# A change to a kernel

A Trainium2 kernel in raw Bass for eight cores. Each change is traced through the code before it is run; then its result is given, and at the end why.

## The inputs

The reference program's inputs, by name, type and shape, before any split over the cores:

~~~text
x: float32 [128, 64, 512]
cond_2048: float32 [128, 512]
L0_cond_coupling: float32 [512, 512]
L0_cond_bias: float32 [512]
L1_cond_W_emb: float32 [512, 1024]
L1_cond_b_emb: float32 [1024]
L1_cond_g_norm: float32 [512]
L1_cond_W_qkv: float32 [512, 1536]
L1_cond_g_q: float32 [32]
L1_cond_g_k: float32 [32]
L1_cond_W_out: float32 [512, 512]
~~~

## The kernel

This version passes the check below. Parts that the changes do not touch are left out, as marked.

~~~python
from contextlib import ExitStack
import numpy as np
import concourse.bass as bass
from concourse import mybir
F32 = mybir.dt.float32
F32R = mybir.dt.float32r
F16 = mybir.dt.float16
I32 = mybir.dt.int32
ALU = mybir.AluOpType
ACT = mybir.ActivationFunctionType
AX = mybir.AxisListType
CORES = 8
P = 128
DT, EPSILON, ALPHA, BETA, CLAMP = 0.01, 0.08, 0.7, 0.8, 20.0
HEADS, EPS = 16, 1e-6
STAGES = 4
P_SHIFT = ALPHA / BETA
def rk4_weights():
    q1, q2, q3, q4, p, drive = np.eye(6)
    half = 0.5 * DT
# ... lines 21 to 26 left out
    base = [
# ... lines 28 to 34 left out
def fhn_attention_program():
    B, T, N = 16, 64, 512
    C = N // P
    CB = C * B
    HALF = CB // 2
    D = N // HEADS
    HG = P // D
    G = HEADS // HG
    HP = HEADS // 2
    TT = P // B
    TILES = T // TT
# ... lines 46 to 52 left out
    STEP, BASE, PNEXT = rk4_weights()
    Q1, Q2, Q3, Q4, PP, DR = range(6)
    STEP_IN = [STEP[3], STEP[0], STEP[1], STEP[2]]
    GAIN = [[float(BASE[s][i] * STEP_IN[i] / STEP[s]) for i in range(4)] for s in range(4)]
    PGAIN = [float(BASE[s][PP] / STEP[s]) for s in range(4)]
    QTOP = [float(PNEXT[i] * STEP_IN[i]) for i in range(4)]
    PTOP = float(PNEXT[PP])
# ... lines 60 to 77 left out
    out = nc.dram_tensor("out", (B, T, N), F32, kind="ExternalOutput").ap()
    x1_scratch = nc.dram_tensor("x1_scratch", (B, T, N), F32, kind="Internal").ap()
    v_scratch = nc.dram_tensor("v_scratch", (B, 2, T, N), F32, kind="Internal").ap()
    with ExitStack() as ctx:
        def sb(name, shape, dt=F32):
            return ctx.enter_context(nc.sbuf_tensor(name, shape, dt))
        def sem(name):
# ... lines 85 to 96 stand in the diff
        ps_S = psum[:, 2:4, :].rearrange("p a n -> p (a n)")
        ps_PT = psum[:, 4:6, :].rearrange("p a n -> p (a n)")
        ident = sb("ident", [P, P])
        ident_16 = sb("ident_16", [P, P], F16)
        ones = sb("ones", [P, P])
        minus_half = sb("minus_half", [P, 1])
        coup_f32 = sb("coup_f32", [P, C, N])
        coup_hi = sb("coup_hi", [P, C, N], F16)
        coup_lo = sb("coup_lo", [P, C, N], F16)
# ... lines 106 to 122 left out
        scale = sb("scale", [P, 1])
        unscale = sb("unscale", [P, 1])
        q_scale = sb("q_scale", [P, STAGES])
        sq_scale = sb("sq_scale", [P, STAGES])
        q_limit = sb("q_limit", [P, 2])
        p_limit = sb("p_limit", [P, 2])
# ... lines 129 to 135 stand in the diff
        tanh_first = sb("tanh_first", [P, C, B], F16)
# ... lines 137 to 152 stand in the diff
        x1_tile = [sb(f"x1_tile{k}", [P, C, B, TT]) for k in range(2)]
        x1_sq = sb("x1_sq", [P, C, P])
        x1_sq_sum = sb("x1_sq_sum", [P, P])
        mean_sq = sb("mean_sq", [P, 1])
# ... lines 157 to 161 left out
        x1_row = sb("x1_row", [P, N])
# ... lines 163 to 192 left out
        cond_in, cols_in, wemb_in, wqkv_in, wout_in, gcols_in = (
            sem(n) for n in ("cond_in", "cols_in", "wemb_in", "wqkv_in", "wout_in", "gcols_in"))
        x_in = [sem(f"x_in{k}") for k in range(XCH)]
        ident_zero, ident_ready, ones_ready, half_ready, zeros_ready = (
            sem(n) for n in ("ident_zero", "ident_ready", "ones_ready", "half_ready", "zeros_ready"))
        max_ready1, maxT_ready, row_max_ready, max_spread, scale_step, scale_ready, scalars_ready = (
            sem(n) for n in ("max_ready1", "maxT_ready", "row_max_ready", "max_spread", "scale_step", "scale_ready",
                             "scalars_ready"))
        coup_hi_ready, coup_lo_ready, bias_ready = sem("coup_hi_ready"), sem("coup_lo_ready"), sem("bias_ready")
        emb_done, emb_step, emb_ready = sem("emb_done"), sem("emb_step"), sem("emb_ready")
        wqkv_hi_ready, wqkv_lo_ready = sem("wqkv_hi_ready"), sem("wqkv_lo_ready")
        wout_hi_ready, wout_lo_ready = sem("wout_hi_ready"), sem("wout_lo_ready")
# ... lines 205 to 219 stand in the diff
        x1_turned, x1_row_ready, qkv_done, shift_rows_ready = (
            sem(n) for n in ("x1_turned", "x1_row_ready", "qkv_done", "shift_rows_ready"))
        qk_scaled, v_scaled, qk_row_ready, v_row_ready = (
            sem(n) for n in ("qk_scaled", "v_scaled", "qk_row_ready", "v_row_ready"))
        x1_stored, v_stored = sem("x1_stored"), sem("v_stored")
        qk_sq_ready, qk_sum_ready, head_eps_ready, head_rms_ready, qk_normed = (
            sem(n) for n in ("qk_sq_ready", "qk_sum_ready", "head_eps_ready", "head_rms_ready", "qk_normed"))
        qk_turned, QT_ready, KT_ready = sem("qk_turned"), sem("QT_ready"), sem("KT_ready")
        v_loaded, x1_loaded, y_stored = (
            [sem(f"{n}{k}") for k in range(2)] for n in ("v_loaded", "x1_loaded", "y_stored"))
        KT_diag_act, KT_diag_dve, S_ready, max_ready, shifted_ready, probs_ready = (
            sem(n) for n in ("KT_diag_act", "KT_diag_dve", "S_ready", "max_ready", "shifted_ready", "probs_ready"))
        sum_ready, rcp_ready, PT_ready, PT_copied, O_ready, o_ready, oT_ready = (
            sem(n) for n in ("sum_ready", "rcp_ready", "PT_ready", "PT_copied", "O_ready", "o_ready", "oT_ready"))
        oT_hi_ready, oT_lo_ready, Y_ready, Y_copied, resid_ready, y_ready = (
            sem(n) for n in ("oT_hi_ready", "oT_lo_ready", "Y_ready", "Y_copied", "resid_ready", "y_ready"))
        def x_wait(eng, t):
            eng.wait_ge(x_in[t * XCH // T], 16)
        def tanh_of(n):
            return tanh_f32[n % 2] if n % STAGES else tanh_step[n // STAGES % 2]
# ... lines 240 to 247 stand in the diff
            return x1_tile[tile % 2][:, :, :, :].rearrange("p c b t -> p c (b t)")
        def by_step(a):
            return a.rearrange("p (b t) -> p b t", t=TT)
        def to_steps(a):
            return a.unsqueeze(2).to_broadcast([P, B, TT])
        def one_in_two(a, e):
# ... lines 254 to 268 stand in the diff
        PART_PIECES = C * N // PIECE
        WQKV_AT, WOUT_AT = 5, 66
        GAINS_AT, DIAG_ZERO_AT = [54, 55], [169, 173]
        WQKV_LO_AT = [7 + k for k in range(len(QKV_PIECES))]
# ... lines 273 to 328 left out
        def _(pe):
            def background(slot):
                if EMB_AT <= slot < EMB_AT + 2 * C * C // EMB_PER_SLOT:
                    if slot == EMB_AT:
                        pe.wait_ge(wemb_in, 16)
                    for j in range(EMB_PER_SLOT):
                        chunk, k = divmod((slot - EMB_AT) * EMB_PER_SLOT + j, C)
                        to = (ps_shift, ps_gain)[chunk // C][:, chunk % C, :]
                        chunk = (chunk + C) % (2 * C)
                        mm = pe.matmul(to, wemb_f32[:, k, chunk * P:(chunk + 1) * P], cond_sb[:, k, :],
                                       start=(k == 0), stop=(k == C - 1))
                        if k == C - 1:
                            mm.then_inc(emb_done, 1)
                for tile, i in [(-1, slot - SHIFT_AT + QKV_AT)] + at(slot):
                    if tile >= 0 and i in SUMSQ_AT:
                        sum_squares(tile, [c for c in range(C) if SUMSQ_AT[c] == i])
                    if tile >= 0 and i == TURN_AT:
# ... lines 346 to 366 stand in the diff
                for g in groups:
                    if g == 0:
# ... lines 369 to 376 stand in the diff
            def project(run, lo, hi):
                tile = run - 1
                for j in range(lo // 2, (hi + 1) // 2):
                    part, r = divmod(j, PRODUCTS)
                    n0, n1 = (max(lo, 2 * j) - 2 * j) * N // 2, (min(hi, 2 * j + 2) - 2 * j) * N // 2
                    x_hi, x_lo = xg_hi[run % 2], xg_lo[run % 2]
                    a, w = ((x_hi, wqkv_hi), (x_hi, wqkv_lo), (x_lo, wqkv_hi))[r // C]
                    c = r % C
                    first = part == (1 if tile == LAST else 0)
                    if first and r < C:
                        pe.wait_ge(xg_hi_ready, C * run + c + 1)
                    if first and r >= 2 * C:
                        pe.wait_ge(xg_lo_ready, C * run + c + 1)
                    if r == 0:
                        if run == 0:
                            pe.wait_ge((emb_ready, emb_step, emb_step)[part], 1)
                            pe.wait_ge(wqkv_hi_ready, PART_PIECES * (part + 1))
                        elif run == 1:
# ... lines 395 to 419 stand in the diff
                    products(coup_hi, tanh_first, range(C), range(C), anew=True)
                    pe.wait_ge(ident_16_ready, 1)
                    sum_issued(tanh_first, anew=True)
                    pe.wait_ge(coup_lo_ready, C)
# ... lines 424 to 438 stand in the diff
            pe.wait_ge(row_max_ready, 1)
            pe.wait_ge(ones_ready, 1)
            pe.matmul(psum[:, 7, 0:1], ones[0:1, :], max_row[0:1, P:P + 1], start=True, stop=True).then_inc(max_spread, 1)
            for n in range(INST):
                couple(n)
                background(n)
            for slot in range(INST, INST + LASTS):
                background(slot)
# ... lines 447 to 453 stand in the diff
            project(LAST + 1, 4 * PRODUCTS, 6 * PRODUCTS)
            turn_qk(LAST, 1, range(G), ps_qkv[1])
            turn_qk(LAST, 0, range(G // 2), ps_qkv[0])
            pe.wait_ge(KT_ready, 2 * TILES)
            turn_qk(LAST, 0, range(G // 2, G), ps_qkv[1])
            def scores(i):
                pe.wait_ge(QT_ready, 2 * TILES)
                pe.wait_ge(KT_diag_act, i + 1)
                pe.wait_ge(KT_diag_dve, i + 1)
                for g in range(G):
                    if i and g % (G // 2) == 0:
                        pe.wait_ge(shifted_ready, 2 * i - 1 + g // (G // 2))
                    for b in range(2):
                        mm = pe.matmul(ps_S[b * T:(b + 1) * T, g * HG * T:(g + 1) * HG * T],
# ... lines 468 to 471 left out
            def transpose_probs(i):
                pe.wait_ge(probs_ready, 2 * i + 2)
                for hp in range(HP):
                    mm = pe.transpose(ps_PT[:, hp * P:(hp + 1) * P],
                                      probs[:, 2 * hp:2 * hp + 2, :].rearrange("p h k -> p (h k)"), ident[:, :])
                mm.then_inc(PT_ready, 1)
            def attend(i):
# ... lines 479 to 482 left out
                for hp in range(HP):
                    for b in range(2):
                        mm = pe.matmul(ps_O[i % 2][b * T:(b + 1) * T, hp * 2 * D:(hp + 1) * 2 * D],
# ... lines 486 to 488 left out
            def transpose_o(i):
# ... lines 490 to 492 left out
                for c in range(C):
                    mm = pe.transpose(ps_oT[:, c * P:(c + 1) * P], o_row[:, c * P:(c + 1) * P], ident[:, :])
                mm.then_inc(oT_ready, 1)
            def project_out(i, groups):
                for j in groups:
# ... lines 498 to 504 left out
                    for c in range(C):
                        mm = pe.matmul(ps_Y, a[:, c, :], w[:, c, :], start=(j == 0 and c == 0), stop=(j == 2 and c == C - 1))
# ... lines 507 to 527 left out
        def _(act):
            to_q = [act.alloc_register(f"to_q{s}") for s in range(STAGES)]
            to_sq = [act.alloc_register(f"to_sq{s}") for s in range(STAGES)]
            def background(slot):
                if WQKV_AT <= slot < WQKV_AT + len(QKV_PIECES):
                    c, j = QKV_PIECES[slot - WQKV_AT]
                    cols = slice(j * PIECE, (j + 1) * PIECE)
# ... lines 535 to 537 left out
                if WOUT_AT <= slot < WOUT_AT + len(OUT_PIECES):
                    c, j = OUT_PIECES[slot - WOUT_AT]
                    cols = slice(j * PIECE, (j + 1) * PIECE)
# ... lines 541 to 546 left out
                if slot in SHIFT_COPY_AT:
                    j = SHIFT_COPY_AT.index(slot)
                    part, half = divmod(j, 2)
                    act.wait_ge(qkv_done, part + 1)
                    act.activation(shift_rows[:, j * PIECE:(j + 1) * PIECE], ps_qkv[part][:, half * PIECE:(half + 1) * PIECE],
                                   ACT.Copy).then_inc(shift_rows_ready, 1)
                for tile, i in at(slot):
                    for c in (c for c in range(C) if SQ_AT[c] == i):
                        act.wait_ge(x1_ready, TT * (tile + 1))
                        if tile:
                            act.wait_ge(sumsq_ready, tile)
                        act.activation(x1_sq[:, c, :], x1_flat(tile)[:, c, :], ACT.Square).then_inc(x1_sq_ready, 1)
                    for c in (c for c in range(C) if HI_AT[c] == i):
                        split_xg(tile, c)
                    if i in ROW_AT:
                        copy_x1_row(tile, ROW_AT.index(i))
# ... lines 563 to 571 stand in the diff
                        act.wait_ge(rms_col_ready, tile + 1)
                        if tile:
                            act.wait_ge(qk_turned, 2 * tile)
                        act.activation(qk_row[:, j * PIECE:(j + 1) * PIECE], ps_qkv[part][:, half * PIECE:(half + 1) * PIECE],
                                       ACT.Copy, scale=rms_col[:, 0:1]).then_inc(qk_scaled, 1)
                    if i in V_COPY_AT:
                        e = V_COPY_AT.index(i)
# ... lines 579 to 590 left out
            def keep_qk(tile, part, bank, halves=range(2)):
                steps = slice(tile * TT, (tile + 1) * TT)
                act.wait_ge(qk_turned, 2 * tile + (part if tile < LAST else 1 - part) + 1)
                if tile == 0:
                    act.wait_ge(gqk_ready, 1)
                    act.wait_ge(wqkv_lo_ready, len(QKV_PIECES))
                for k in halves:
                    turned = bank[:, k * PIECE:(k + 1) * PIECE].rearrange("p (g b t) -> p g b t", g=G // 2, t=TT)
                    for g in range(G // 2):
                        if part == 0:
                            o = act.activation(QT_parts[k][:, g, :, steps], turned[:, g, :, :], ACT.Copy, scale=gqk_col[:, 0:1])
                        else:
                            o = act.activation(KT[:, k * G // 2 + g, :, steps], turned[:, g, :, :], ACT.Copy)
                    o.then_inc((QT_ready, KT_ready)[part], 1)
            def split_xg(tile, c):
                act.wait_ge(xg_ready, C * tile + c + 1)
                if tile:
                    act.wait_ge(qkv_done, 3 * tile)
                act.activation(xg_hi[(tile + 1) % 2][:, c, :], xg[:, c, :], ACT.Copy).then_inc(xg_hi_ready, 1)
            def copy_x1_row(tile, half):
                cols = slice(half * PIECE, (half + 1) * PIECE)
# ... lines 612 to 628 stand in the diff
                    act.wait_ge(moved_ready, t - 1)
                for h in range(2):
                    half = slice(h * HALF, (h + 1) * HALF)
                    act.wait_ge(input_ready, 2 * n + h + 1)
                    act.activation(tanh_of(n)[:, half], stage_in(n)[:, half], ACT.Tanh, scale=to_q[s]).then_inc(tanh_f32_ready, 1)
            act.wait_ge(scale_ready, 1)
            for c in range(C):
                act.activation(coup_hi[:, c, :], coup_f32[:, c, :], ACT.Copy, scale=scale[:, 0:1]).then_inc(coup_hi_ready, 1)
            act.wait_ge(scalars_ready, 1)
            for n in range(INST):
                t, s = divmod(n, STAGES)
                if t == 0:
# ... lines 641 to 651 stand in the diff
                    act.wait_ge(zeros_ready, 3)
                    act.wait_ge(KT_ready, 2 * TILES)
                if i >= 2:
                    act.wait_ge(S_ready, 2 * i - 2)
                for h in range(HG // 2):
                    r = slice(h * D, (h + 1) * D)
                    o = act.activation(KT_diag[i % 2][r, :, :, h, :], KT[r, :, 2 * i:2 * i + 2, :], ACT.Copy)
                o.then_inc(KT_diag_act, 1)
            act.wait_ge(sumsq_ready, LAST)
            act.wait_ge(x1_ready, T)
# ... lines 662 to 713 left out
        @block.vector
        def _(dve):
            stt = dve.scalar_tensor_tensor
            def mean_square(tile):
# ... lines 718 to 724 stand in the diff
                if tile:
                    dve.wait_ge(head_eps_ready, 4 * (tile - 1) + j + 1)
                dve.tensor_reduce(head_sum[:, heads], qk_sq[:, j % 2, :].rearrange("p (h d) -> p h d", d=D), AX.X, ALU.add).then_inc(qk_sum_ready, 1)
            def background(slot):
                if slot in GS_AT:
                    scale_and_shift(GS_AT.index(slot))
                if slot in GAINS_AT:
                    head_gains(GAINS_AT.index(slot))
                for tile, i in at(slot):
                    if i == MEAN_AT:
                        mean_square(tile)
                    for j in (j for j in range(4) if HEAD_SUM_AT[j] == i):
                        sum_heads(tile, j)
# ... lines 738 to 752 left out
            def last_tile():
# ... lines 754 to 768 left out
                for k, part in enumerate((1, 0)):
                    cols = slice(part * N, (part + 1) * N)
# ... lines 771 to 791 left out
            def scale_and_shift(step):
                cols = lambda a: a.unsqueeze(2).to_broadcast([P, C, B])
# ... lines 794 to 799 left out
                else:
                    dve.wait_ge(emb_step, 1)
                    stt(gs[:, :, :], gs[:, :, :], 1.0, cols(g_norm_col[:, :]), ALU.add, ALU.mult).then_inc(emb_ready, 1)
            def head_gains(step):
                if step == 0:
                    dve.wait_ge(gcols_in, 16 * 2 * HG)
                    dve.tensor_tensor(gqk_col[:, :], gq_col[:, :], gk_col[:, :], ALU.mult).then_inc(gqk_step, 1)
                else:
                    dve.wait_ge(gqk_step, 1)
                    dve.tensor_scalar(gqk_col[:, :], gqk_col[:, :], float(D) * float(D) ** -0.5, None, ALU.mult).then_inc(gqk_ready, 1)
            def gather(n, h):
# ... lines 811 to 840 stand in the diff
                if n == 0:
# ... lines 842 to 913 stand in the diff
                tanh_change(n, 1)
                find_own(n)
                add_to_p(t, 3)
                find_known(n)
                clip_p(t)
            def find_scale():
# ... lines 920 to 934 left out
                then(dve.tensor_copy(exponent[:, :], psum[:, 7, 0:1]))
                then(dve.tensor_scalar(bits(exponent), bits(exponent), 0xFF * one, None, ALU.bitwise_and))
                then(dve.tensor_scalar(bits(exponent), bits(exponent), float((127 - 30) * one), float((127 + 50) * one), ALU.max, ALU.min))
                dve.tensor_scalar(bits(scale), bits(exponent), -1.0, float((127 + 14 + 127) * one), ALU.mult, ALU.add).then_inc(scale_ready, 1)
                then(dve.tensor_scalar(bits(unscale), bits(exponent), float(-14 * one), None, ALU.add))
                dve.wait_ge(scale_ready, 1)
                dve.wait_ge(cond_in, 16)
                flat = cond_sb[:, :, :].rearrange("p c b -> p (c b)")
# ... lines 943 to 948 stand in the diff
                    dve.wait_ge(coup_hi_ready, c + 1)
                    stt(coup_lo[:, c, :], coup_f32[:, c, :], scale[:, 0:1], coup_hi[:, c, :], ALU.mult, ALU.subtract).then_inc(coup_lo_ready, 1)
            find_scale()
            for n in range(INST):
                (stage0, stage1, stage2, stage3)[n % STAGES](n // STAGES)
                gather(n, 0)
                gather(n, 1)
            clip_q(T)
            add_x1(T - 1)
            for slot in range(INST, INST + LASTS):
# ... lines 959 to 986 left out
            def split_oT(i):
                dve.wait_ge(oT_hi_ready, i + 1)
                flat = "p c n -> p (c n)"
# ... lines 990 to 1022 left out
        def _(pool):
# ... lines 1024 to 1029 left out
            def add_drive0(t):
                pool.wait_ge(drive_ready, t + 1)
                pool.wait_ge(p_ready, t + 1)
                pool.tensor_tensor(pd_part[:, 0, :], drive[:, :], p_state[:, :], ALU.subtract).then_inc(pd_ready, 1)
            def find_moved(t):
                pool.wait_ge(tanh_f32_ready, 2 * STAGES * t + 2)
                if t >= 2:
                    pool.wait_ge(moved_used, t - 1)
                pool.tensor_tensor(tanh_moved[:, :, :].rearrange("p c b -> p (c b)"), tanh_step[t % 2][:, :],
                                   tanh_step[(t - 1) % 2][:, :], ALU.subtract).then_inc(moved_ready, 1)
            def add_drive(t):
# ... lines 1041 to 1049 stand in the diff
                pool.tensor_scalar(head_eps[:, h], head_sum[:, h], D * EPS, None, ALU.add).then_inc(head_eps_ready, pieces)
                pool.wait_ge(head_eps_ready, done + pieces)
                if done >= 4:
                    pool.wait_ge(qk_normed, done - 4 + pieces)
                pool.tensor_tensor(head_rms[:, h], head_eps[:, h], minus_half[:, 0:1].to_broadcast([P, heads]), ALU.pow).then_inc(head_rms_ready, pieces)
# ... lines 1055 to 1067 left out
            def background(slot):
                for hi, lo, f32, pieces, slots, hi_ready, lo_ready in (
                        (wqkv_hi, wqkv_lo, wqkv_f32, QKV_PIECES, WQKV_LO_AT, wqkv_hi_ready, wqkv_lo_ready),
                        (wout_hi, wout_lo, wout_f32, OUT_PIECES, WOUT_LO_AT, wout_hi_ready, wout_lo_ready)):
                    for k in (k for k in range(len(pieces)) if slots[k] == slot):
                        c, j = pieces[k]
                        cols = slice(j * PIECE, (j + 1) * PIECE)
# ... lines 1075 to 1086 left out
                for tile, i in at(slot):
# ... lines 1088 to 1101 left out
                    for j in (j for j in range(4) if QK_ADD_AT[j] == i):
                        cols = slice(j * PIECE, (j + 1) * PIECE)
# ... lines 1104 to 1137 left out
            pool.affine_select(out=ident[:, :], in_=ident[:, :], compare_op=ALU.not_equal, fill=1.0,
                               base=0, pattern=[[-1, P]], channel_multiplier=1).then_inc(ident_ready, 1)
# ... lines 1140 to 1179 left out
def kernel(x, cond_2048, L0_cond_coupling, L0_cond_bias, L1_cond_W_emb, L1_cond_b_emb, L1_cond_g_norm,
# ... lines 1181 to 1194 left out
    for core in range(CORES):
        own = slice(core * b, (core + 1) * b)
# ... lines 1197 to 1203 left out
~~~

## The check

Each version is built for the chip and then run in the instruction-level simulator with its race detector on. The run must end, and the outputs must be finite and agree with the reference within bounds. A version can fail by a data race, a semaphore race, a deadlock, NaN or inf, wrong values, a read of memory that it has not written, or a refusal by the build. The simulator fills memory that was never written with NaN and refuses most reads of bytes that still belong to an earlier tile. The race detector takes semaphore waits and drains, with what follows from them, as order. Queue order serves between TensorE's matmuls and transposes, except in the row-tile case below; on another engine it does not order a compute instruction's write after an earlier compute instruction's read, whatever the distance. It also counts as data races, when nothing orders them, two engines on one PSUM bank and 32-partition quadrant, reads included; two matmuls from different row tiles of one tiling mode into one bank and quadrant; and two Pool instructions in which different Q7 cores both read or both write the same 16 partitions, the cores being counted from each operand's start partition. A wait on an engine's compute instruction covers its earlier compute instructions. Most reads of SBUF or PSUM bytes last written under another tensor's name are refused, padding included.

## Change 1, to the kernel above

~~~diff
--- before.py
+++ after.py
@@ -85,12 +85,15 @@
             return ctx.enter_context(nc.semaphore(name))
         psum = ctx.enter_context(nc.psum_tensor("psum", [P, 8, 512], F32))
         ps_couple = [psum[:, 2 * h, 0:HALF] for h in range(2)]
-        ps_issued = psum[:, 1, 0:CB]
-        ps_turn = psum[:, 3, :]
+        ps_issued = psum[:, 4, 0:CB]
+        ps_sq = psum[:, 3, 0:CB]
+        ps_own_use = psum[:, 1, :].rearrange("p (k x) -> p k x", x=CB)
+        q1, p_sum, own0 = (ps_own_use[:, k, :] for k in range(3))
+        base = ps_own_use[:, 3:3 + STAGES, :]
         def ps_chunk(chunk):
             return psum[:, 2 * (chunk // 2), (chunk % 2) * B:(chunk % 2 + 1) * B]
-        ps_tile = psum[:, 4, :]
-        ps_sumsq = psum[:, 4, 0:1]
+        ps_tile = [psum[:, 4 if tile == TILES - 1 else 6, :] for tile in range(TILES)]
+        ps_sumsq = [a[:, 0:1] for a in ps_tile]
         ps_qkv = [psum[:, 5 + n, :] for n in range(3)]
         ps_shift, ps_gain = (psum[:, 5 + n, 0:CB].rearrange("p (c b) -> p c b", b=B) for n in range(2))
         ps_O, ps_oT, ps_Y = [psum[:, 0, :], psum[:, 6, :]], psum[:, 1, :], psum[:, 7, :]
@@ -129,7 +132,6 @@
         x_all = sb("x_all", [P, T, CB])
         cond_sb = sb("cond_sb", [P, C, B])
         q_first = sb("q_first", [P, CB])
-        q1 = sb("q1", [P, CB])
         stage_out = [sb(f"stage_out{s}", [P, CB]) for s in range(STAGES)]
         tanh_step = [sb(f"tanh_step{k}", [P, CB]) for k in range(2)]
         tanh_f32 = [sb(f"tanh_f32{k}", [P, CB]) for k in range(2)]
@@ -137,16 +139,15 @@
         tanh_moved = sb("tanh_moved", [P, C, B], F16)
         tanh_delta = sb("tanh_delta", [P, C, B], F16)
         p_state = sb("p_state", [P, CB])
-        p_sum = sb("p_sum", [P, CB])
-        q_sq = sb("q_sq", [P, CB])
         x_scaled = sb("x_scaled", [P, CB])
         drive = sb("drive", [P, CB])
         sq_limit = sb("sq_limit", [P, 1])
         p_part = sb("p_part", [P, STAGES, CB])
         pd_part = sb("pd_part", [P, STAGES, CB])
-        q1_part = sb("q1_part", [P, STAGES, CB])
-        base = sb("base", [P, STAGES, CB])
         own = sb("own", [P, CB])
+        q1_copy = sb("q1_copy", [P, CB])
+        base0 = sb("base0", [P, CB])
+        p_first = sb("p_first", [P, CB])
         known = [sb(f"known{k}", [P, CB]) for k in range(2)]
         gs = sb("gs", [P, C, B])
         shift = sb("shift", [P, C, B])
@@ -205,15 +206,13 @@
         gqk_ready, gqk_step = sem("gqk_ready"), sem("gqk_step")
         input_ready, tanh_f32_ready, tanh_first_ready, delta_ready, coupled = (
             sem(n) for n in ("input_ready", "tanh_f32_ready", "tanh_first_ready", "delta_ready", "coupled"))
-        issued_summed, moved_ready, moved_used, ident_16_ready = (
-            sem(n) for n in ("issued_summed", "moved_ready", "moved_used", "ident_16_ready"))
+        moved_ready, moved_used, ident_16_ready = (sem(n) for n in ("moved_ready", "moved_used", "ident_16_ready"))
         sq_ready, own_ready, base_ready, known_ready = (
             sem(n) for n in ("sq_ready", "own_ready", "base_ready", "known_ready"))
         q1_ready, p_ready, p_part_ready, p_sum_first, p_sum_step = (
             sem(n) for n in ("q1_ready", "p_ready", "p_part_ready", "p_sum_first", "p_sum_step"))
-        x_scaled_ready, drive_ready, pd_ready, q1_part_ready = (
-            sem(n) for n in ("x_scaled_ready", "drive_ready", "pd_ready", "q1_part_ready"))
-        base23_ready, base3_step = sem("base23_ready"), sem("base3_step")
+        x_scaled_ready, drive_ready, pd_ready = (sem(n) for n in ("x_scaled_ready", "drive_ready", "pd_ready"))
+        base2_step, base3_step, q1_copied = sem("base2_step"), sem("base3_step"), sem("q1_copied")
         x1_ready, x1_sq_ready, x1_sq_summed, sumsq_ready, mean_ready, rms_col_ready = (
             sem(n) for n in ("x1_ready", "x1_sq_ready", "x1_sq_summed", "sumsq_ready", "mean_ready", "rms_col_ready"))
         xg_ready, xg_hi_ready, xg_lo_ready = sem("xg_ready"), sem("xg_hi_ready"), sem("xg_lo_ready")
@@ -240,8 +239,8 @@
         def stage_in(n):
             return q_first if n == 0 else stage_out[(n - 1) % STAGES]
         LAST = TILES - 1
-        def halves_before(d):
-            return sum(PRODUCT_HALVES[slot % 4] for slot in range(d))
+        def halves_before(d, tile):
+            return min(sum((SHIFT_HALVES if tile < 0 else PRODUCT_HALVES)[slot % 4] for slot in range(d)), 2 * 3 * PRODUCTS)
         def at(slot):
             return [(tile, slot - SLOTS * (tile + 1)) for tile in range(LAST) if 0 <= slot - SLOTS * (tile + 1) < LASTS]
         def x1_flat(tile):
@@ -254,15 +253,15 @@
             return a.rearrange("p (h e d) -> p h e d", e=2, d=D)[:, :, e, :]
         SQ_AT, SUMSQ_AT, MEAN_AT, RMS_AT, TURN_AT, ROW_AT = [2, 2, 3, 3], [4, 5, 5, 5], 6, 7, 7, [9, 10]
         XG_AT, HI_AT, LO_AT = [2, 3, 4, 4], [3, 5, 5, 6], [5, 6, 7, 7]
-        QKV_AT, PRODUCT_HALVES, MOVED_STAGE = 8, [4, 4, 2, 4], 3
+        QKV_AT, PRODUCT_HALVES, SHIFT_HALVES, MOVED_STAGE = 8, [3, 3, 2, 3], [4, 4, 2, 4], 3
         PRODUCTS = 3 * C
-        QK_COPY_AT, V_COPY_AT = [15, 16, 22, 23], [29, 30]
-        QK_ADD_AT, V_ADD_AT = [16, 17, 23, 24], [31, 32]
-        HEAD_SQ_AT, HEAD_SUM_AT, HEAD_ROOT_AT, HEAD_NORM_AT = [18, 19, 25, 26], [20, 24, 28, 32], [21, 25, 29, 33], [22, 27, 30, 35]
-        QT_AT, KT_AT, QT_COPY_AT, KT_COPY_AT = [29, 29, 31, 31], [37, 37, 39, 39], 32, 40
+        QK_COPY_AT, V_COPY_AT = [17, 18, 26, 27], [34, 35]
+        QK_ADD_AT, V_ADD_AT = [18, 19, 27, 28], [36, 37]
+        HEAD_SQ_AT, HEAD_SUM_AT, HEAD_ROOT_AT, HEAD_NORM_AT = [20, 21, 28, 29], [21, 22, 29, 30], [22, 23, 30, 31], [24, 25, 32, 33]
+        QT_AT, KT_AT, QT_COPY_AT, KT_COPY_AT = [27, 27, 28, 28], [34, 34, 35, 35], 29, 36
         LASTS = KT_COPY_AT + 1
         EMB_AT, EMB_PER_SLOT, GS_AT, SHIFT_HI_AT, SHIFT_LO_AT, SHIFT_AT = 1, 2, [12, 17, 18], [14, 15, 16, 17], [15, 17, 19, 21], 20
-        SHIFT_COPY_AT = [27, 28, 34, 35, 44, 45]
+        SHIFT_COPY_AT = [27, 28, 34, 35, 42, 43]
         PIECE = 256
         QKV_PIECES = [(c, j) for j in range(3 * N // PIECE) for c in range(C)]
         OUT_PIECES = [(c, j) for j in range(N // PIECE) for c in range(C)]
@@ -346,21 +345,21 @@
                         turn(tile)
                     for part, slots in ((0, QT_AT), (1, KT_AT)):
                         if tile >= 0 and i in slots:
-                            turn_qk(tile, part, [g for g in range(G) if slots[g] == i], ps_turn)
-                    if QKV_AT <= i and halves_before(i - QKV_AT) < 2 * 3 * PRODUCTS:
-                        project(tile + 1, halves_before(i - QKV_AT), min(halves_before(i - QKV_AT + 1), 2 * 3 * PRODUCTS))
+                            turn_qk(tile, part, [g for g in range(G) if slots[g] == i], ps_qkv[0])
+                    if QKV_AT <= i and halves_before(i - QKV_AT, tile) < 2 * 3 * PRODUCTS:
+                        project(tile + 1, halves_before(i - QKV_AT, tile), halves_before(i - QKV_AT + 1, tile))
             def sum_squares(tile, chunks):
                 if tile:
                     pe.wait_ge(x1_row_ready, 2 * tile)
                 for c in chunks:
                     pe.wait_ge(x1_sq_ready, C * tile + c + 1)
-                    mm = pe.matmul(ps_sumsq, x1_sq[:, c, :], ones[:, 0:1], start=(c == 0), stop=(c == C - 1))
+                    mm = pe.matmul(ps_sumsq[tile], x1_sq[:, c, :], ones[:, 0:1], start=(c == 0), stop=(c == C - 1))
                     if c == C - 1:
                         mm.then_inc(sumsq_ready, 1)
             def turn(tile):
                 pe.wait_ge(mean_ready, tile + 1)
                 for c in range(C):
-                    mm = pe.transpose(ps_tile[:, c * P:(c + 1) * P], x1_flat(tile)[:, c, :], ident[:, :])
+                    mm = pe.transpose(ps_tile[tile][:, c * P:(c + 1) * P], x1_flat(tile)[:, c, :], ident[:, :])
                     if c == C - 1:
                         mm.then_inc(x1_turned, 1)
             def turn_qk(tile, part, groups, bank):
@@ -369,8 +368,6 @@
                         pe.wait_ge(qk_normed, 4 * tile + 2 * (part if tile < LAST else 1 - part) + 2)
                         if part and tile < LAST:
                             pe.wait_ge(QT_ready, 2 * tile + 2)
-                        if part == 0 and 0 < tile < LAST:
-                            pe.wait_ge(KT_ready, 2 * tile)
                     mm = pe.transpose(bank[:, g * P:(g + 1) * P], qk_row[:, part * N + g * P:part * N + (g + 1) * P], ident[:, :])
                     if g == G - 1:
                         mm.then_inc(qk_turned, 1)
@@ -395,25 +392,28 @@
                             pe.wait_ge(shift_rows_ready, 2 * (part + 1))
                         elif part < 2:
                             pe.wait_ge(qk_scaled, len(QK_COPY_AT) * (tile - 1) + 2 * (part + 1))
+                            if part == 0:
+                                pe.wait_ge(KT_ready, 2 * tile)
                         else:
                             pe.wait_ge(v_scaled, 2 * tile)
                     if run == 0 and r == C:
                         pe.wait_ge(wqkv_lo_ready, PART_PIECES * (part + 1))
                     mm = pe.matmul(ps_qkv[part][:, n0:n1], a[:, c, :], w[:, c, part * N + n0:part * N + n1],
-                                   start=(r == 0), stop=(r == PRODUCTS - 1))
+                                   start=(r == 0 and n0 == 0), stop=(r == PRODUCTS - 1 and n1 == N), skip_group_check=True)
                     if r == PRODUCTS - 1 and n1 == N:
                         mm.then_inc(qkv_done, 1)
             def couple(n):
                 first, second = range(2), range(2, C)
-                def products(w, x, ks, chunks, anew=False):
+                def products(w, x, ks, chunks, after=None, anew=False):
                     for k in ks:
                         for chunk in chunks:
                             mm = pe.matmul(ps_chunk(chunk), w[:, k, chunk * P:(chunk + 1) * P], x[:, k, :],
                                            start=(anew and k == 0 and chunk % 2 == 0), stop=(k == C - 1), skip_group_check=True)
+                            if after and k == ks[0] and chunk == chunks[0]:
+                                mm._wait_ge(*after)
                     return mm
                 def sum_issued(x, anew=False):
-                    return pe.matmul(ps_issued, ident_16[:, :], x[:, :, :].rearrange("p c b -> p (c b)"),
-                                     start=anew, stop=True, skip_group_check=True)
+                    pe.matmul(ps_issued, ident_16[:, :], x[:, :, :].rearrange("p c b -> p (c b)"), start=anew, stop=True, skip_group_check=True)
                 if n == 0:
                     pe.wait_ge(tanh_first_ready, 1)
                     pe.wait_ge(coup_hi_ready, C)
@@ -424,15 +424,12 @@
                     products(coup_lo, tanh_first, range(C), range(C))
                 pe.wait_ge(input_ready, 2 * n + 2)
                 if n % STAGES == MOVED_STAGE and n > STAGES:
-                    pe.wait_ge(moved_ready, n // STAGES)
-                    products(coup_lo, tanh_moved, range(C), range(C)).then_inc(moved_used, 1)
-                pe.wait_ge(delta_ready, 2 * n + 1)
-                products(coup_hi, tanh_delta, first, first)
-                products(coup_hi, tanh_delta, first, second)
-                pe.wait_ge(delta_ready, 2 * n + 2)
+                    products(coup_lo, tanh_moved, range(C), range(C), after=(moved_ready, n // STAGES)).then_inc(moved_used, 1)
+                products(coup_hi, tanh_delta, first, first, after=(delta_ready, 2 * n + 1))
+                products(coup_hi, tanh_delta, first, second, after=(delta_ready, 2 * n + 2))
                 products(coup_hi, tanh_delta, second, first).then_inc(coupled, 1)
+                sum_issued(tanh_delta)
                 products(coup_hi, tanh_delta, second, second).then_inc(coupled, 1)
-                sum_issued(tanh_delta).then_inc(issued_summed, 1)
             pe.wait_ge(ident_ready, 1)
             pe.wait_ge(max_ready1, C + 1)
             pe.transpose(psum[0:1, 6, 0:P], coup_max[:, C:C + 1], ident[:, :]).then_inc(maxT_ready, 1)
@@ -447,7 +444,7 @@
             project(LAST + 1, 2 * PRODUCTS, 2 * (PRODUCTS + C))
             pe.wait_ge(x1_row_ready, 2 * LAST)
             pe.wait_ge(x1_sq_summed, 1)
-            pe.matmul(ps_sumsq, x1_sq_sum[:, :], ones[:, 0:1], start=True, stop=True).then_inc(sumsq_ready, 1)
+            pe.matmul(ps_sumsq[LAST], x1_sq_sum[:, :], ones[:, 0:1], start=True, stop=True).then_inc(sumsq_ready, 1)
             project(LAST + 1, 2 * (PRODUCTS + C), 4 * PRODUCTS)
             project(LAST + 1, 0, 2 * PRODUCTS)
             turn(LAST)
@@ -563,9 +560,9 @@
                     for j in (j for j in range(4) if HEAD_SQ_AT[j] == i):
                         square_heads(tile, j)
                     if i == QT_COPY_AT:
-                        keep_qk(tile, 0, ps_turn)
+                        keep_qk(tile, 0, ps_qkv[0])
                     if i == KT_COPY_AT:
-                        keep_qk(tile, 1, ps_turn)
+                        keep_qk(tile, 1, ps_qkv[0])
                     for j in (j for j in range(4) if QK_COPY_AT[j] == i):
                         part, half = divmod(j, 2)
                         act.wait_ge(qkv_done, 3 * (tile + 1) + part + 1)
@@ -612,17 +609,13 @@
                 act.wait_ge(x1_turned, tile + 1)
                 if tile:
                     act.wait_ge(x1_stored, 16 * tile)
-                act.activation(x1_row[:, cols], ps_tile[:, cols], ACT.Copy).then_inc(x1_row_ready, 1)
+                act.activation(x1_row[:, cols], ps_tile[tile][:, cols], ACT.Copy).then_inc(x1_row_ready, 1)
             def split_p(t):
                 act.wait_ge(p_ready, t + 1)
                 for s in range(1, STAGES):
                     act.activation(p_part[:, s, :], p_state[:, :], ACT.Copy, scale=PGAIN[s]).then_inc(p_part_ready, 1)
-            def split_q1(t):
-                act.wait_ge(q1_ready, t + 1)
-                for s in range(2, STAGES):
-                    act.activation(q1_part[:, s, :], q1[:, :], ACT.Copy, scale=GAIN[s][0]).then_inc(q1_part_ready, 1)
             def start_p(t):
-                act.activation(p_sum[:, :], p_state[:, :], ACT.Copy, scale=PTOP).then_inc(p_sum_first, 1)
+                act.activation(p_first[:, :], p_state[:, :], ACT.Copy, scale=PTOP).then_inc(p_sum_first, 1)
             def tanh(n):
                 t, s = divmod(n, STAGES)
                 if s == 0 and t >= 2:
@@ -641,11 +634,10 @@
                     act.reg_load(to_q[s], q_scale[0:1, s:s + 1].bitcast(I32))
                     act.reg_load(to_sq[s], sq_scale[0:1, s:s + 1].bitcast(I32))
                 tanh(n)
-                act.activation(q_sq[:, :], stage_in(n)[:, :], ACT.Square, scale=to_sq[s]).then_inc(sq_ready, 1)
+                act.activation(ps_sq, stage_in(n)[:, :], ACT.Square, scale=to_sq[s]).then_inc(sq_ready, 1)
                 if s == 0:
                     split_p(t)
                     start_p(t)
-                    split_q1(t)
                 background(n)
             def spread_KT(i):
                 if i == 0:
@@ -718,7 +710,7 @@
                 dve.wait_ge(sumsq_ready, tile + 1)
                 if tile:
                     dve.wait_ge(rms_col_ready, tile)
-                dve.tensor_scalar(mean_sq[:, :], ps_sumsq, 1.0 / N, EPS, ALU.mult, ALU.add).then_inc(mean_ready, 1)
+                dve.tensor_scalar(mean_sq[:, :], ps_sumsq[tile], 1.0 / N, EPS, ALU.mult, ALU.add).then_inc(mean_ready, 1)
             def sum_heads(tile, j):
                 heads = slice(j * HEADS // 2, (j + 1) * HEADS // 2)
                 dve.wait_ge(qk_sq_ready, 4 * tile + j + 1)
@@ -811,30 +803,30 @@
                 half = slice(h * HALF, (h + 1) * HALF)
                 if h == 0:
                     dve.wait_ge(known_ready, n + 1)
-                dve.wait_ge(coupled, 2 * n + h + 1)
-                dve.tensor_tensor(stage_out[n % STAGES][:, half], ps_couple[h], known[n % 2][:, half], ALU.add).then_inc(input_ready, 1)
-            def clip_q(t):
-                dve.wait_ge(input_ready, 2 * STAGES * t + 2)
-                dve.tensor_scalar(q1[:, :], stage_out[STAGES - 1][:, :], q_limit[:, 0:1], q_limit[:, 1:2],
-                                  ALU.min, ALU.max).then_inc(q1_ready, 1)
+                dve.tensor_tensor(stage_out[n % STAGES][:, half], ps_couple[h], known[n % 2][:, half],
+                                  ALU.add)._wait_ge(coupled, 2 * n + h + 1).then_inc(input_ready, 1)
+            def clip_q(t, to=None):
+                dst, done = (q1, q1_ready) if to is None else to
+                dve.tensor_scalar(dst[:, :], stage_out[STAGES - 1][:, :], q_limit[:, 0:1], q_limit[:, 1:2], ALU.min,
+                                  ALU.max)._wait_ge(input_ready, 2 * STAGES * t + 2).then_inc(done, 1)
             def add_x1(t):
                 tile, k = divmod(t, TT)
-                dve.wait_ge(q1_ready, t + 2)
                 if k == 0 and tile >= 2:
                     dve.wait_ge(x1_turned, tile - 1)
                     dve.wait_ge(x1_sq_ready, C * (tile - 1))
                     dve.wait_ge(xg_ready, C * (tile - 1))
                 stt(x1_tile[tile % 2][:, :, :, k], q1[:, :].rearrange("p (c b) -> p c b", b=B), q_scale[:, 0:1],
-                    x_all[:, t, :].rearrange("p (c b) -> p c b", b=B), ALU.mult, ALU.add).then_inc(x1_ready, 1)
+                    x_all[:, t, :].rearrange("p (c b) -> p c b", b=B), ALU.mult, ALU.add)._wait_ge(q1_ready, t + 2).then_inc(x1_ready, 1)
             def add_to(dst, src, weight, other):
                 return stt(dst, src, weight, other, ALU.mult, ALU.add)
             def add_to_p(t, s):
                 if s == 0:
-                    dve.wait_ge(p_sum_first, t + 1)
+                    dve.wait_ge(q1_ready, t + 1)
+                    add_to(p_sum[:, :], q1[:, :], QTOP[0], p_first[:, :])._wait_ge(p_sum_first, t + 1).then_inc(p_sum_step, 1)
                 else:
-                    dve.wait_ge(p_sum_step, STAGES * t + s)
-                src = q1 if s == 0 else stage_out[s - 1]
-                add_to(p_sum[:, :], src[:, :], QTOP[s], p_sum[:, :]).then_inc(p_sum_step, 1)
+                    dve.wait_ge(input_ready, 2 * (STAGES * t + s) + 2)
+                    add_to(p_sum[:, :], stage_out[s - 1][:, :], QTOP[s],
+                           p_sum[:, :])._wait_ge(p_sum_step, STAGES * t + s).then_inc(p_sum_step, 1)
             def tanh_change(n, h):
                 chunks, half = slice(2 * h, 2 * h + 2), slice(h * HALF, (h + 1) * HALF)
                 by_chunk = lambda a: a.rearrange("p (c b) -> p c b", b=B)
@@ -842,72 +834,66 @@
                     dve.wait_ge(tanh_first_ready, 1)
                     issued = tanh_first[:, chunks, :]
                 else:
-                    if h == 0:
-                        dve.wait_ge(issued_summed, n)
                     issued = by_chunk(ps_issued[:, half])
-                dve.wait_ge(tanh_f32_ready, 2 * n + h + 1)
-                dve.tensor_tensor(tanh_delta[:, chunks, :], by_chunk(tanh_of(n)[:, half]), issued, ALU.subtract).then_inc(delta_ready, 1)
+                dve.tensor_tensor(tanh_delta[:, chunks, :], by_chunk(tanh_of(n)[:, half]), issued,
+                                  ALU.subtract)._wait_ge(tanh_f32_ready, 2 * n + h + 1).then_inc(delta_ready, 1)
+            def find_own(n):
+                stt(own[:, :], ps_sq, -GAIN[n % STAGES][n % STAGES], stage_in(n)[:, :], ALU.add,
+                    ALU.mult)._wait_ge(sq_ready, n + 1).then_inc(own_ready, 1)
             def find_known(n):
                 dve.wait_ge(base_ready, n + 1)
-                dve.wait_ge(own_ready, n + 1)
-                dve.tensor_tensor(known[n % 2][:, :], base[:, n % STAGES, :], own[:, :], ALU.subtract).then_inc(known_ready, 1)
-            def find_own(n):
-                t, s = divmod(n, STAGES)
-                dve.wait_ge(sq_ready, n + 1)
-                if s == 0:
-                    dve.wait_ge(q1_ready, t + 1)
-                    if t == 0:
-                        dve.wait_ge(scalars_ready, 6)
-                    stt(own[:, :], q_sq[:, :], sq_limit[:, 0:1], q1[:, :], ALU.min, ALU.mult).then_inc(own_ready, 1)
-                else:
-                    stt(own[:, :], q_sq[:, :], -GAIN[s][s], stage_out[s - 1][:, :], ALU.add, ALU.mult).then_inc(own_ready, 1)
+                dve.tensor_tensor(known[n % 2][:, :], base[:, n % STAGES, :], own[:, :],
+                                  ALU.subtract)._wait_ge(own_ready, n + 1).then_inc(known_ready, 1)
             def clip_p(t):
-                dve.wait_ge(p_sum_step, STAGES * (t + 1))
-                dve.tensor_scalar(p_state[:, :], p_sum[:, :], p_limit[:, 0:1], p_limit[:, 1:2], ALU.min, ALU.max).then_inc(p_ready, 1)
+                dve.tensor_scalar(p_state[:, :], p_sum[:, :], p_limit[:, 0:1], p_limit[:, 1:2], ALU.min,
+                                  ALU.max)._wait_ge(p_sum_step, STAGES * (t + 1)).then_inc(p_ready, 1)
             def stage0(t):
                 n = STAGES * t
-                background(n)
                 if t:
                     clip_q(t)
+                    clip_q(t, (q1_copy, q1_copied))
                 else:
                     dve.wait_ge(tanh_f32_ready, 2)
                     dve.tensor_copy(tanh_first[:, :, :].rearrange("p c b -> p (c b)"), tanh_of(0)[:, :]).then_inc(tanh_first_ready, 1)
+                background(n)
                 tanh_change(n, 0)
                 tanh_change(n, 1)
-                dve.wait_ge(pd_ready, 2 * t + 1)
                 dve.wait_ge(q1_ready, t + 1)
-                add_to(base[:, 0, :], q1[:, :], GAIN[0][0], pd_part[:, 0, :]).then_inc(base_ready, 1)
-                find_own(n)
-                find_known(n)
+                add_to(base0[:, :], q1[:, :], GAIN[0][0], pd_part[:, 0, :])._wait_ge(pd_ready, 2 * t + 1).then_inc(base_ready, 1)
+                dve.wait_ge(q1_copied, t + 1)
+                if t == 0:
+                    dve.wait_ge(scalars_ready, 6)
+                stt(own0[:, :], ps_sq, sq_limit[:, 0:1], q1_copy[:, :], ALU.min, ALU.mult)._wait_ge(sq_ready, n + 1).then_inc(own_ready, 1)
+                dve.wait_ge(base_ready, n + 1)
+                dve.tensor_tensor(known[n % 2][:, :], base0[:, :], own0[:, :], ALU.subtract)._wait_ge(own_ready, n + 1).then_inc(known_ready, 1)
             def stage1(t):
                 n = STAGES * t + 1
                 if t:
                     add_x1(t - 1)
-                add_to_p(t, 0)
                 background(n)
                 tanh_change(n, 0)
                 tanh_change(n, 1)
                 find_own(n)
-                dve.wait_ge(pd_ready, 2 * t + 2)
-                add_to(base[:, 1, :], q1[:, :], GAIN[1][0], pd_part[:, 1, :]).then_inc(base_ready, 1)
+                add_to(base[:, 1, :], q1[:, :], GAIN[1][0], pd_part[:, 1, :])._wait_ge(pd_ready, 2 * t + 2).then_inc(base_ready, 1)
+                add_to_p(t, 0)
                 find_known(n)
+                add_to(base[:, 2, :], q1[:, :], GAIN[2][0], pd_part[:, 2, :]).then_inc(base2_step, 1)
             def stage2(t):
                 n = STAGES * t + 2
                 dve.wait_ge(input_ready, 2 * n)
-                dve.wait_ge(base23_ready, t + 1)
-                add_to(base[:, 2, :], stage_out[0][:, :], GAIN[2][1], base[:, 2, :]).then_inc(base_ready, 1)
+                add_to(base[:, 2, :], stage_out[0][:, :], GAIN[2][1], base[:, 2, :])._wait_ge(base2_step, t + 1).then_inc(base_ready, 1)
                 add_to_p(t, 1)
                 background(n)
                 tanh_change(n, 0)
                 tanh_change(n, 1)
                 find_own(n)
-                add_to(base[:, 3, :], stage_out[0][:, :], GAIN[3][1], base[:, 3, :]).then_inc(base3_step, 1)
+                add_to(base[:, 3, :], q1[:, :], GAIN[3][0], pd_part[:, 3, :]).then_inc(base3_step, 1)
                 find_known(n)
+                add_to(base[:, 3, :], stage_out[0][:, :], GAIN[3][1], base[:, 3, :])._wait_ge(base3_step, 2 * t + 1).then_inc(base3_step, 1)
             def stage3(t):
                 n = STAGES * t + 3
                 dve.wait_ge(input_ready, 2 * n)
-                dve.wait_ge(base3_step, t + 1)
-                add_to(base[:, 3, :], stage_out[1][:, :], GAIN[3][2], base[:, 3, :]).then_inc(base_ready, 1)
+                add_to(base[:, 3, :], stage_out[1][:, :], GAIN[3][2], base[:, 3, :])._wait_ge(base3_step, 2 * t + 2).then_inc(base_ready, 1)
                 add_to_p(t, 2)
                 background(n)
                 tanh_change(n, 0)
@@ -943,6 +929,7 @@
                 dve.tensor_scalar(p_state[:, :], flat, -P_SHIFT, scale[:, 0:1], ALU.add, ALU.mult).then_inc(p_ready, 1)
                 dve.tensor_scalar(q_first[:, :], flat, scale[:, 0:1], 1.0 / STEP_IN[0], ALU.mult, ALU.mult).then_inc(input_ready, 2)
                 dve.tensor_scalar(q1[:, :], flat, scale[:, 0:1], 1.0 / STEP_IN[0], ALU.mult, ALU.mult).then_inc(q1_ready, 1)
+                dve.tensor_scalar(q1_copy[:, :], flat, scale[:, 0:1], 1.0 / STEP_IN[0], ALU.mult, ALU.mult).then_inc(q1_copied, 1)
                 dve.wait_ge(cols_in, 48)
                 dve.tensor_scalar(bias_s[:, :], bias_col[:, :], -P_SHIFT, scale[:, 0:1], ALU.add, ALU.mult).then_inc(bias_ready, 1)
                 for c in range(C):
@@ -1041,9 +1028,6 @@
                 pool.wait_ge(p_part_ready, 3 * t + 3)
                 pool.tensor_tensor(pd_part[:, 1:STAGES, :], p_part[:, 1:STAGES, :],
                                    drive[:, :].unsqueeze(1).to_broadcast([P, STAGES - 1, CB]), ALU.add).then_inc(pd_ready, 1)
-                pool.wait_ge(pd_ready, 2 * t + 2)
-                pool.wait_ge(q1_part_ready, 2 * t + 2)
-                pool.tensor_tensor(base[:, 2:STAGES, :], q1_part[:, 2:STAGES, :], pd_part[:, 2:STAGES, :], ALU.add).then_inc(base23_ready, 1)
             def head_roots(done, first, heads, pieces):
                 h = slice(first, first + heads)
                 pool.wait_ge(qk_sum_ready, done + pieces)
~~~

### Trace

1. The hunks in order.
 - PSUM map: `ps_issued` to bank 4, new `ps_sq` in bank 3, `q1`, `p_sum`, `own0` and `base` in bank 1, `ps_tile` and `ps_sumsq` per tile (bank 6, the last tile bank 4).
 - SBUF: `q1`, `p_sum`, `q_sq`, `q1_part` and `base` go; `q1_copy`, `base0` and `p_first` come.
 - Semaphores: `issued_summed`, `q1_part_ready` and `base23_ready` go; `base2_step` and `q1_copied` come.
 - Schedule: `halves_before` takes the tile, `PRODUCT_HALVES` becomes `[3, 3, 2, 3]`, and many `_AT` tables move.
 - PE: `turn_qk` targets `ps_qkv[0]`, `project` changes start flags and waits on `KT_ready`, `couple` attaches waits to matmuls.
 - ACT: `Square` writes `ps_sq`, `start_p` writes `p_first`, `split_q1` goes.
 - DVE: stages reworked over the new operands, waits attached. Pool: the `base` addition goes.

2. Operands. Does a VectorE instruction read two PSUM tensors? The Trainium skill's PSUM page says the second would be read as zeros. `add_to_p(t, 0)` takes `q1` (PSUM) and `p_first` (SBUF); later ones take `stage_out` (SBUF) and `p_sum`. `own0` takes `ps_sq` and `q1_copy`. `known` takes `base0` and `own0`, or `base` and `own`. `tanh_change` takes an SBUF tanh and `ps_issued`. `base[:, 1]` takes `q1` and `pd_part`. Each has one PSUM tensor, all fp32. Pool's printed lines no longer touch `base` or `q1`. Legal.

3. Bank 1 holds 512/64 = 8 slices: 0, 1, 2 and 3 to 6 are used. During the loop only DVE touches it in printed code. `q1` and `q1_copy` are both first written in the start-up lines, with `q1_ready` and `q1_copied` at 1, which satisfies `t + 1` at t = 0. At t = 1 `clip_q` brings each to 2.

4. Rewriting `q1` at t+1: are earlier DVE reads complete? The reads into `base[:, 1]`, `base[:, 2]`, `base[:, 3]` and `p_sum` are followed by waits on `base_ready`, `base2_step`, `base3_step` and `p_sum_step`. `base3_step` goes 2t+1, then 2t+2, with matching waits. `own0`'s reader is closed by `known_ready` in `gather`.

5. Bank 3: `Square` for n writes `ps_sq` after `tanh(n)`, whose `input_ready` wait reaches 2n+2. That covers `gather(n-1)`, later on DVE than `find_own(n-1)`'s read. DVE's read waits `sq_ready, n + 1`. Ordered both ways.

6. Bank 4 without `issued_summed`: does `tanh_change(n)` read before the sum? `sum_issued(tanh_delta)` now precedes the last `products(...).then_inc(coupled, 1)`. `gather(n-1, 1)` waits `coupled` 2n, which covers the sum, and `tanh_change(n)` follows that gather. In the other direction the sum follows the matmul that waits `delta_ready` 2n+2. The attached wait is on the matmul whose moving operand is `tanh_delta`; the stationary `coup_hi` was ready long before. Closed.

7. Partial halves in `project`: PE slot d = 8 covers halves 22 to 25, so part 1's first product runs as n0 = 0 alone. `start=(r == 0 and n0 == 0)` clears the bank once; the second half finds its bits clear and overwrites, as the PSUM page states for a matmul without `first_mm`. Right sums.

8. Part ends for steady tiles: cumulative halves 3, 6, 8, 11 and then +11 per four slots. Part 0 (24) ends at d = 8, i = 16; part 1 (48) at d = 17, i = 25; part 2 (72) at d = 25, i = 33. Copies at 17/18, 26/27 and 34/35 follow. The shift run ends its parts at slots 26, 33 and 40, before copies at 27/28, 34/35 and 42/43.

9. Bank 6 shared by `ps_tile` and `ps_qkv[1]`: the tile uses it at i = 4 to 10, part 1 starts at i = 16. PE at i = 16 has waited `delta_ready`, which follows ACT's tanh of that slot, itself after the row copies at 9 and 10. The next sum of squares is at relative slot 36 (`SLOTS` being TT·STAGES = 32, its definition not printed), after the ACT copies at 26 and 27. Ordered.

10. Bank 5: the QT turn at 27/28 waits on `qk_normed`; the KT turn waits `QT_ready`; the next run's part 0 waits `KT_ready, 2 * tile`. The removed `KT_ready` wait is replaced there.

11. Is every entry of the new tables reachable? `at(slot)` yields i only where `0 <= slot - SLOTS * (tile + 1) < LASTS`. `LASTS = KT_COPY_AT + 1`, and `KT_COPY_AT` is now 36, so `LASTS` is 37 and i runs 0 to 36. Before, `LASTS` was 41 and the largest entry was 40. New maxima: `KT_AT` 35, `HEAD_NORM_AT` 33, `V_COPY_AT` 35, `QK_ADD_AT` 28, `V_ADD_AT = [36, 37]`. The entry 37 lies outside the window.

12. Can i = 37 arrive otherwise? For tile 0 it would be slot 69, if `SLOTS` is 32; there `at(69)` offers tile 1 with i = 5 and drops tile 0. The epilogue loops `range(INST, INST + LASTS)` use the same window for tile 6. So half 1 of the V addition is issued for no tile from 0 to 6, wherever it is driven by `at`. The line consuming `V_ADD_AT` is left out; the neighbouring `QK_ADD_AT` line sits in Pool's `for tile, i in at(slot):`, and the table is in the same i units as `V_COPY_AT`.

13. Consequence: with two halves per tile, `v_row_ready` would gain one per tile instead of two. The V store and `v_stored`, whose lines are left out, would stand behind that count; `v_loaded` then feeds attention. A consumer expecting two increments never passes. The alternative, a wait that does not count the second half, would leave an unadded or late V; the existence of `v_row_ready` beside `v_scaled` makes a stuck wait the more likely form.

14. Weighing: the bank moves, PSUM operand counts, split start flags and dropped semaphores all close. The unreachable entry 37 is fixed by printed arithmetic and holds on every schedule. The forecast is a hang on the V row's missing second half; the hidden consumer lines are the remaining doubt.

Verdict before the run: it deadlocks (chance of passing: 8 in 100).

### Result

The version deadlocked.

~~~text
DeadlockException: Deadlock detected!
simulate(): machine quiescent with 43 timeline(s) still parked — deadlock:
  core 0 I-10955: parked on SemWait { wait: SyncWait { sync_type: semaphore, id: 139, ant_name: Some("tanh_f32_ready"), wait_mode: sem_ge_imm, wait_value: Some(199), wait_reg: None }, receive_overhead_ns: 7 }
  core 0 I-13977: parked on SemWait { wait: SyncWait { sync_type: semaphore, id: 151, ant_name: Some("p_ready"), wait_mode: sem_ge_imm, wait_value: Some(26), wait_reg: None }, receive_overhead_ns: 8 }
  core 0 I-2633: parked on SemWait { wait: SyncWait { sync_type: semaphore, id: 141, ant_name: Some("delta_ready"), wait_mode: sem_ge_imm, wait_value: Some(199), wait_reg: None }, receive_overhead_ns: 29 }
[cut]
~~~

## Trying a fix

Steps 11 to 13 found it. The DVE wait for `tanh_f32_ready` 199 and PE's for `delta_ready` 199 belong to n = 99; ACT, its line cut, likely stopped at slot 98, where tile 1's i = 34 V copy needs tile 0's unfinished row. The window must include 37.

~~~diff
--- before.py
+++ after.py
@@ -260,5 +260,5 @@
         HEAD_SQ_AT, HEAD_SUM_AT, HEAD_ROOT_AT, HEAD_NORM_AT = [20, 21, 28, 29], [21, 22, 29, 30], [22, 23, 30, 31], [24, 25, 32, 33]
         QT_AT, KT_AT, QT_COPY_AT, KT_COPY_AT = [27, 27, 28, 28], [34, 34, 35, 35], 29, 36
-        LASTS = KT_COPY_AT + 1
+        LASTS = max(KT_COPY_AT, V_ADD_AT[-1]) + 1
         EMB_AT, EMB_PER_SLOT, GS_AT, SHIFT_HI_AT, SHIFT_LO_AT, SHIFT_AT = 1, 2, [12, 17, 18], [14, 15, 16, 17], [15, 17, 19, 21], 20
         SHIFT_COPY_AT = [27, 28, 34, 35, 42, 43]
~~~

`LASTS` becomes 38, so `at` yields i = 37 and both V halves are added for tiles 0 to 6. No other printed table holds 37, and `project` has its 72 halves by then. The closing loops gain one slot on every engine that uses them. The main risk is a race or wrong value past slot 98 that the deadlock hid, since the banks moved; the printed orders for those banks appear closed. Chance of passing: 77 in 100.

The patched version passed the check.

The run confirms that the window's end was the whole of what stopped the check; which hidden wait held ACT is still a guess at left-out lines, and the patched version was not run on a chip. The patch cures the fault: the second V addition is now issued, and the change keeps all of its parts. `V_ADD_AT = [35, 36]` would be another place to mend, untested.

## Why change 1 failed

The deciding rule comes from the kernel's code: `at(slot)` offers a tile only while i is below `LASTS`, and an entry at or above it is dropped without an error. Before the change `KT_COPY_AT` was 40, the largest entry of the printed tables that are counted in i, and `V_ADD_AT` ended at 32, so every such entry fitted. A chip would hang too: the Trainium skill's page on debugging hangs names unsatisfiable semaphore waits as a cause.

The trace in hindsight. Step 11 decided it, and step 12 placed the loss at slot 69 and at tiles 0 to 6; both hold when recounted. The arithmetic of step 8 holds too: 22, 47 and 69 halves before the ending slots 16, 25 and 33, and the shift parts ending at 26, 33 and 40.

Steps 12 and 13 rested on left-out lines: where `V_ADD_AT` is consumed and which wait sticks. The result settles that something does stick, and the patched version that this window brings it about. It fits ACT stopping at tile 1's V copy in slot 98, which the trace did not work out. No second fault showed.

To carry over. When a schedule's slot tables are moved, compare the largest entry of every table with the window that dispatches it, in the same units, above all when the window's end is derived from a table that is no longer the last.
